# A change to a kernel

A Trainium2 kernel in raw Bass. Each change is traced through the code before it is run; then its result is given, and at the end why.

## The inputs

From the reference program:

~~~python
kernel_name = 'mk_audio_tower_d1_tok_audfeat256_r4_bad35e'
~~~

The reference program's inputs, by name, type and shape:

~~~text
x: float32 [64, 4, 256]
L0_tok_W1: float32 [64, 4]
L0_tok_b1: float32 [64]
L0_tok_W2: float32 [64, 64]
L0_tok_b2: float32 [64]
L0_tok_W3: float32 [64, 4]
L0_tok_b3: float32 [64]
L0_tok_W4: float32 [64, 64]
L0_tok_b4: float32 [64]
L0_attn_Wq: float32 [64, 64]
L0_attn_bq: float32 [64]
L0_attn_Wk: float32 [64, 64]
L0_attn_bk: float32 [64]
L0_attn_Wv: float32 [64, 64]
L0_attn_bv: float32 [64]
L0_attn_Wg: float32 [64, 192]
L0_attn_bg: float32 [192]
L0_attn_input_bias: float32 [64]
L0_attn_norm_scale: float32 [64]
L0_ffn_Wr: float32 [64, 8]
L0_ffn_br: float32 [8]
L0_ffn_W1: float32 [8, 64, 64]
L0_ffn_b1: float32 [8, 64]
L0_ffn_g1: float32 [8, 64]
L0_ffn_be1: float32 [8, 64]
L0_ffn_m1: float32 [8, 64]
L0_ffn_v1: float32 [8, 64]
L0_ffn_W2: float32 [8, 64, 64]
L0_ffn_b2: float32 [8, 64]
L0_ffn_g2: float32 [8, 64]
L0_ffn_be2: float32 [8, 64]
L0_ffn_m2: float32 [8, 64]
L0_ffn_v2: float32 [8, 64]
L0_ffn_Wo: float32 [8, 64, 64]
L0_ffn_bo: float32 [8, 64]
~~~

## The kernel

This version passes the check below. Parts that the changes do not touch are left out, as marked.

~~~python
from contextlib import ExitStack
import concourse.bass as bass
from concourse import mybir
F32 = mybir.dt.float32
ALU = mybir.AluOpType
ACT = mybir.ActivationFunctionType
AX_X = mybir.AxisListType.X
P = 128
D = 64
T = 256
NB = 64
GB = 8
SB = GB // 2
G = NB // GB
PC = SB * T
HC = PC // 2
C = 128
REF = 0.45
E = 8
LN_EXP, LN, EXP_TANH = "natural_log_exp_and_others", "natural_log", "exp_and_others"
EP = E // 2
# ... lines 22 to 24 left out
TOK_EPS, RMS_EPS, BN_EPS = 1e-5, 1e-8, 1e-3
ROWS = ["tok_b1", "tok_b2", "tok_b3", "tok_b4", "bq", "bk", "bv", "bgi", "bgf", "bgo", "input_bias", "norm_scale"]
BN_ROWS = ["b1", "g1", "be1", "m1", "v1", "b2", "g2", "be2", "m2", "v2"]
NM, NV, NBN = 4, len(ROWS), len(BN_ROWS) * EP
SCORE_BANK = (0, 1, 2, 3, 0, 1, 0, 1)
# ... lines 30 to 34 left out
def build(nc, x, tok_W1, tok_b1, tok_W2, tok_b2, tok_W3, tok_b3, tok_W4, tok_b4, Wq, bq, Wk, bk, Wv, bv,
          Wg, bg, input_bias, norm_scale, Wr, br, W1, b1, g1, be1, m1, v1, W2, b2, g2, be2, m2, v2, Wo, bo, out):
    with ExitStack() as ctx:
        def sb(name, shape):
            return ctx.enter_context(nc.sbuf_tensor(name, shape, F32))
        def sem(name):
            return ctx.enter_context(nc.semaphore(name))
        ident = sb("ident", [P, P])
# ... lines 43 to 46 left out
        cols = sb("cols", [P, NV + NBN])
        wac = sb("wac", [4, P])
# ... lines 49 to 57 stand in the diff
        bo_w = sb("bo_w", [E, P])
# ... lines 59 to 64 stand in the diff
        decay_ends = sb("decay_ends", [P, G * GB])
        X = sb("X", [4, GB * T])
        A = sb("A", [P, GB * T])
        CT = sb("CT", [P, PC])
# ... lines 69 to 71 left out
        SQ = sb("SQ", [P, PC])
        XC_IS = sb("XC_IS", [P, PC])
        RS_FS = sb("RS_FS", [P, PC])
        LF_UT = sb("LF_UT", [P, PC])
        LI = sb("LI", [P, PC])
        K_NN = sb("K_NN", [P, PC])
        KZ = sb("KZ", [P, 2, PC])
        Q = sb("Q", [P, PC])
        V = sb("V", [P, PC])
# ... lines 81 to 84 left out
        AT = sb("AT", [P, GB, 3 * C])
        ends = sb("ends", [P, GB])
        lam = sb("lam", [P, GB])
        SQL = sb("SQL", [P, PC])
        RSL = sb("RSL", [P, PC])
# ... lines 90 to 92 left out
        wide_i = ctx.enter_context(nc.sbuf_tensor("wide_i", [1, 1], mybir.dt.int32))
        sel = RSL[:, HC:HC + P]
        vk, m_row, mq = SQL[:, 0:HC], SQL[:, HC:PC], RSL[:, 0:HC]
        mix_rows = SQL[0:NM, 0:P]
        att_rows = SQL[0:NV - NM, 2 * P:3 * P]
# ... lines 98 to 108 stand in the diff
        wx = M[:, 16:32].rearrange("p (t e) -> p t e", t=2)
        wmx, wsm, wrc = M[:, 32:34], M[:, 34:36], M[:, 36:38]
        wt = Q[0:E, 0:T]
# ... lines 112 to 118 stand in the diff
        A3 = A[:, :].rearrange("p (n c) -> p n c", c=T)
        Z3 = Z[:, :].rearrange("p (n c) -> p n c", c=T)
# ... lines 121 to 123 left out
        half = [slice(0, D), slice(D, P)]
        def hs(h):
            return slice(HC * h, HC * h + HC)
        def tc(j):
            return slice(512 * j, 512 * j + 512)
        def rowsof(ap, c=T):
            return ap.rearrange("p (n c) -> p n c", c=c)
        def hh(a, h):
            return HH[:, bass.ds(a * PC + HC * h, HC)]
        def xn2(a, h):
            return XN2[:, bass.ds(a * PC + HC * h, HC)]
# ... lines 135 to 141 left out
        mix_loaded = sem("mix_loaded")
        bn_loaded = sem("bn_loaded")
        att_loaded = sem("att_loaded")
        ffn_loaded = sem("ffn_loaded")
        x_in = sem("x_in")
        w_cleared = sem("w_cleared")
        cleared = sem("cleared")
        id_ready = sem("id_ready")
        mask_ready = sem("mask_ready")
        mats = sem("mats")
        side_ready = sem("side_ready")
        setup_mm = sem("setup_mm")
        setup_out = sem("setup_out")
        derived = sem("derived")
# ... lines 156 to 161 stand in the diff
            "proj_mm", "f_out", "i_out", "k_out", "q_out", "v_out", "o_out", "kz_out",
            "f_abs", "f_exp", "f_log", "lf_out", "li_out", "m_out", "t1_out", "lf2_out", "lg_out",
# ... lines 164 to 166 left out
            "at_mm", "at_out", "ut_mm", "ut_out", "av_mm", "tmp_out", "hr_a", "hr_out", "o_h",
            "sqo_out", "rms_mm", "rms_add", "rr_ln", "rr_out", "y_out", "h2_out",
# ... lines 169 to 175 stand in the diff
                engine.wait_ge(semaphore, count)
        range_min, range_mm, range_all, wide_ready = (sem(n) for n in ("range_min", "range_mm", "range_all", "wide_ready"))
        feat_cleared, hr_cleared = sem("feat_cleared"), sem("hr_cleared")
        rec, bcast_mm = sem("rec"), sem("bcast_mm")
        REC = 7
        ahead = {n: sem("ahead_" + n) for n in ("l1_mm", "h1", "l2_mm", "h2")}
# ... lines 182 to 188 left out
        def plain_pass(engine, turn, prepare=None, again=None):
            engine.wait_ge(wide_ready, 1)
            wide = engine.value_load(wide_i[:, :], min_val=0, max_val=1)
            with engine.If(wide != 0):
                if prepare:
                    prepare()
                with engine.Fori(0, G) as g:
# ... lines 196 to 198 left out
                engine.wait_ge(s["feat_out"], 2 * SB * G)
                if again:
# ... lines 201 to 207 stand in the diff
            engine.dma_start(dst.rearrange("a (t d) -> a t d", t=2),
                             v.rearrange("(a t d) -> a t d", a=n, t=1).to_broadcast([n, 2, D]))\
                .then_inc(loaded, 16)
        block = ctx.enter_context(nc.Block())
        @block.sync
        def _(sp):
            def load_x(g):
                return sp.dma_start(X[:, :].rearrange("d (b l) -> d b l", l=T),
                                    x[bass.ds(g * GB, GB)].rearrange("b d l -> d b l"))
            with nc.allow_non_contiguous_dma(reason="weights of 64 x 4"):
                sp.dma_start(wac[:, 0:D], tok_W1.rearrange("o d -> d o")).then_inc(mix_loaded, 16)
                sp.dma_start(wac[:, D:P], tok_W3.rearrange("o d -> d o")).then_inc(mix_loaded, 16)
            for n, v in (("tok_b1", tok_b1), ("tok_b2", tok_b2), ("tok_b3", tok_b3), ("tok_b4", tok_b4)):
                load_rows(sp, n, v)
            load_x(0).then_inc(x_in, 16)
            sp.wait_ge(mix_loaded, 16 * N_MIX)
            sp.wait_ge(w_cleared, 2)
            for i, w in enumerate((Wg[:, D:2 * D], Wg[:, 0:D], Wk, Wq, Wv, Wg[:, 2 * D:3 * D])):
                for h in range(2):
                    sp.dma_start(wproj[half[h], i, D * h:D * h + D], w).then_inc(att_loaded, 16)
# ... lines 228 to 233 stand in the diff
            sp.wait_ge(wide_ready, 1)
            wide = sp.value_load(wide_i[:, :], min_val=0, max_val=1)
            with sp.If(wide != 0):
                with sp.Fori(0, G) as g:
                    sp.wait_ge(s["ac_mm"], 4 * (g + G))
                    load_x(g).then_inc(x_in, 16)
            ov = out.rearrange("(g s f n) (p r) d -> g s f p n (r d)", g=G, s=2, f=2, n=2, r=2)
            with sp.Fori(0, G) as g:
                for f in range(2):
                    for k in range(2):
                        sp.wait_ge(b["tr_out"], 4 * g + 2 * f + k + 1)
                        sp.dma_start(ov[bass.ds(g, 1), k, f].rearrange("a p n c -> (a p) n c"),
                                     OUTT[f][:, k]).then_inc(stored[f], 16)
            for f in range(2):
                sp.wait_ge(stored[f], 16 * 2 * G)
        @block.gpsimd
        def _(pool):
            nc.gpsimd.memset(w2_raw[:, :], 0.0).then_inc(w_cleared, 1)
            nc.gpsimd.memset(ident[:, :], 0.0).then_inc(id_ready, 1)
            pool.wait_ge(id_ready, 1)
# ... lines 254 to 260 stand in the diff
            nc.gpsimd.memset(M3[:, :, 0:1], 0.0).then_inc(cleared, 1)
            nc.gpsimd.memset(feat[:, :], 0.0).then_inc(cleared, 1)
# ... lines 263 to 265 left out
            pool.wait_ge(mask_ready, 1)
            for c in (0, 2):
# ... lines 268 to 284 stand in the diff
            pool.wait_ge(cleared, 6)
            pool.wait_ge(side_ready, 4)
            def turn(it, att, late, plain=False):
# ... lines 288 to 291 left out
                if att:
# ... lines 293 to 295 left out
                    for k in range(2):
                        nc.gpsimd.tensor_tensor(KZ[:, k, :], K_NN[:, :], side[:, k:k + 1].to_broadcast([P, PC]),
                                                ALU.mult).then_inc(s["kz_out"], 1)
# ... lines 299 to 303 left out
                if att:
# ... lines 305 to 314 left out
                    nc.gpsimd.tensor_tensor(LI[:, :], LI[:, :], NC_[:, :], ALU.add).then_inc(s["ar_out"], 1)
# ... lines 316 to 326 left out
                    nc.gpsimd.tensor_tensor(EO[:, :], EO[:, :], NC_[:, :], ALU.add).then_inc(s["ee_out"], 1)
# ... lines 328 to 335 left out
            with pool.Fori(3, G + 1) as it:
# ... lines 337 to 341 left out
            def clear_feat():
                pool.wait_ge(s["feat_out"], SB * G)
                pool.wait_ge(ahead["h2"], 2 * N_AHEAD)
                nc.gpsimd.memset(feat[:, :], 0.0).then_inc(feat_cleared, 1)
                nc.gpsimd.memset(U3[:, :, 0:1], 0.0).then_inc(feat_cleared, 1)
# ... lines 347 to 360 stand in the diff
            for h in range(2):
                act.dma_start(w2_raw[half[h], D * h:D * h + D], tok_W2).then_inc(mix_loaded, 16)
            act.dma_start(w4_raw.rearrange("o (t d) -> o t d", t=2),
                          tok_W4.rearrange("o (t d) -> o t d", t=1).to_broadcast([D, 2, D])).then_inc(mix_loaded, 16)
            nc.scalar.preload_act_table_set(LN_EXP)
            act.wait_ge(derived, 2)
            def inputs(it, js):
                for i in js:
                    j = JS[i]
                    act.wait_ge(s["ac_mm"], 4 * it + i + 1)
                    nc.scalar.activation(A3[half[0], 2 * j:2 * j + 2, :], rowsof(TB[j][half[0], :]), ACT.Identity,
                                         bias=a_bias[half[0], :]).then_inc(s["a_out"], 1)
                    nc.scalar.activation(A3[half[1], 2 * j:2 * j + 2, ::-1], rowsof(TB[j][half[0], :]), ACT.Identity,
                                         bias=a_bias[half[0], :]).then_inc(s["a_out"], 1)
            def relu(it, k, js):
                for i in js:
                    j = JS[i]
                    act.wait_ge(s["mix_add"], 28 * it + 4 * k + i + 1)
                    nc.scalar.activation(U3[:, 2 * j:2 * j + 2, 1:UW], Z3[:, 2 * j:2 * j + 2, :], ACT.Relu)\
                        .then_inc(s["mix_relu"], 1)
            def last_relu(it, js):
                for i in js:
                    j = JS_LAST[i]
                    act.wait_ge(s["mix_add"], 28 * it + 24 + i + 1)
                    nc.scalar.activation(UF3[half[0], 2 * j:2 * j + 2, 1:T], Z3[half[0], 2 * j:2 * j + 2, 0:T - 1],
                                         ACT.Relu).then_inc(s["uf_out"], 1)
                    nc.scalar.activation(UF3[half[1], 2 * j:2 * j + 2, 0:T - 1],
                                         Z3[half[1], 2 * j:2 * j + 2, T - 2::-1], ACT.Relu).then_inc(s["uf_out"], 1)
            def ahead_step(i, done=0):
                if i < N_AHEAD:
# ... lines 391 to 405 stand in the diff
                last = isinstance(it, int) and it == G
                last_late = isinstance(it, int) and it == G + 1
# ... lines 408 to 534 left out
                if att and not plain:
                    for h in range(2):
                        act.wait_ge(s["ut_mm"], 2 * a + h + 1)
                        nc.scalar.activation(LF_UT[:, hs(h)], QB[h][:, :], ACT.Identity).then_inc(s["ut_out"], 1)
# ... lines 539 to 544 left out
                if att and not plain:
                    act.wait_ge(s["lam_out"], a + 1)
                    for n in range(SB):
                        act.wait_ge(s["av_mm"], SB * a + n + 1)
                        nc.scalar.activation(SQ[:, C * n:C * n + C], QB[n][:, C:2 * C], ACT.Identity,
                                             scale=lam[:, 2 * n:2 * n + 1]).then_inc(s["tmp_out"], 1)
                if att:
                    act.wait_ge(s["ee_out"], a + 1)
                    nc.scalar.activation(EO[:, :], EO[:, :], ACT.Exp, scale=-1.0).then_inc(s["et_out"], 1)
                if mix:
                    for h in range(2):
                        act.wait_ge(s["fin_add"], 2 * it + h + 1)
                        nc.scalar.activation(hh(gm, h), Z[:, hs(h)], ACT.Relu, bias=c_bias).then_inc(s["h1_out"], 1)
# ... lines 558 to 560 left out
            act.wait_ge(setup_out, 5)
            for i, n in enumerate(("v1", "v2")):
# ... lines 563 to 572 stand in the diff
            plain_pass(act, turn, again=ahead_step)
            for t in range(2):
# ... lines 575 to 600 stand in the diff
            for _ in range(N_WARM):
                pe.matmul(QB[0][:, 0:P], ident[:, :], ident[:, :], start=True, stop=True)
            pe.wait_ge(mix_loaded, 16 * N_MIX)
            pe.transpose(TB[0][:, 0:P], w2_raw, ident[:, :]).then_inc(setup_mm, 1)
            pe.transpose(TB[1][:, 0:D], w4_raw, ident[0:D, 0:D]).then_inc(setup_mm, 1)
            pe.transpose(TB[2][:, 0:NM], mix_rows, ident[0:NM, 0:NM]).then_inc(setup_mm, 1)
            pe.wait_ge(setup_out, 3)
            pe.wait_ge(cleared, 6)
            def inputs(it, js):
                for j in js:
                    pe.matmul(TB[j][:, :], wac[:, :], X[:, tc(j)], start=True, stop=True).then_inc(s["ac_mm"], 1)
# ... lines 612 to 630 left out
            def scores(a, bs):
                for bb in bs:
                    k, n = bb // SB, bb % SB
                    bank = QB[SCORE_BANK[bb]]
# ... lines 635 to 645 left out
            def values(a, n):
# ... lines 647 to 650 left out
                for c, w in ((0, T), (1, C)):
                    for k in range(2):
                        mm = pe.matmul(QB[n][half[k], T * c:T * c + w],
                                       LF_UT[:, C * (2 * n + c) + D * k:C * (2 * n + c) + D * k + D],
                                       AT[:, SB * k + n, T * c:T * c + w], start=True, stop=True)
                mm.then_inc(s["av_mm"], 1)
            def final(it, h):
                pe.wait_ge(s["uf_out"], 8 * it + 4 * h + 4)
                for k in range(2):
# ... lines 660 to 680 stand in the diff
                last = isinstance(it, int) and it == G
                last_late = isinstance(it, int) and it == G + 1
                if plain:
                    settle(pe, it, mix, att, late)
                if mix:
                    pe.wait_ge(x_in, 16 * it + 16)
                    after(pe, s["mix_add"], 28 * it)
# ... lines 688 to 767 left out
                if att and not plain:
                    for h in range(2):
                        pe.wait_ge(s["u_out"], 2 * a + h + 1)
                        pe.wait_ge(s["at_out"], GB * a + 6 + h + 1)
                        for c in range(4):
                            mm = pe.transpose(QB[h][:, C * c:C * c + C], V[:, HC * h + C * c:HC * h + C * c + C],
# ... lines 774 to 800 left out
            pe.wait_ge(att_loaded, 16 * N_ATT)
            pe.transpose(QB[2][:, 0:NV - NM], att_rows, ident[0:NV - NM, 0:NV - NM]).then_inc(setup_mm, 1)
            pe.wait_ge(bn_loaded, 16 * N_BN)
            pe.transpose(QB[3][:, 0:NBN], bn_rows, ident[0:NBN, 0:NBN]).then_inc(setup_mm, 1)
            pe.wait_ge(setup_out, 5)
            pe.wait_ge(mats, 9)
            turn(1, True, True, False)
# ... lines 808 to 814 stand in the diff
            pe.transpose(QB[0][0:1, 0:P], wide_f[:, 0:1], ident[:, :]).then_inc(range_mm, 1)
# ... lines 816 to 820 left out
            pe.wait_ge(bn_ready, 8)
            for t in range(2):
                pe.matmul(QB[t][:, 0:E], feat[:, P * t:P * t + P], wr[:, :], start=True, stop=False)
                pe.matmul(QB[t][:, 0:E], ones_row[:, :], br_row[:, :], start=False, stop=True)\
                    .then_inc(b["lg_mm"], 1)
            pe.wait_ge(ahead["h2"], 2 * N_AHEAD)
            for t in range(2):
                pe.wait_ge(b["wb"], t + 1)
                for p in range(EP):
                    mm = pe.matmul(TB[p][:, P * t:P * t + P], wb[:, t, P * p:P * p + P], ident[:, :],
                                   start=True, stop=True)
            mm.then_inc(b["w_mm"], 1)
# ... lines 833 to 896 stand in the diff
                for h in range(2):
                    nc.vector.memset(side[half[h], k:k + 1], float(h == k)).then_inc(side_ready, 1)
            for m, v in ((mean_mat, 1.0 / D), (sum_mat, 1.0)):
                for h in range(2):
                    nc.vector.memset(m[half[h], D * h:D * h + D], v).then_inc(mats, 1)
                    nc.vector.memset(m[half[h], D * (1 - h):D * (1 - h) + D], 0.0).then_inc(mats, 1)
            dve.wait_ge(mats, 8)
            dve.wait_ge(id_ready, 2)
            nc.vector.tensor_tensor(center_mat[:, :], ident[:, :], mean_mat[:, :], ALU.subtract).then_inc(mats, 1)
            for i, (dst, src) in enumerate(((w2T[:, :], TB[0][:, 0:P]), (w4T[:, :], TB[1][:, 0:D]),
                                            (cols[:, 0:NM], TB[2][:, 0:NM]))):
                dve.wait_ge(setup_mm, i + 1)
                nc.vector.tensor_copy(dst, src).then_inc(setup_out, 1)
            dve.wait_ge(setup_out, 3)
            nc.vector.tensor_tensor(a_bias, col("tok_b1"), col("tok_b2"), ALU.add).then_inc(derived, 1)
            nc.vector.scalar_tensor_tensor(out=c_bias, in0=col("tok_b4"), scalar=2.0, in1=col("tok_b3"),
                                           op0=ALU.mult, op1=ALU.add).then_inc(derived, 1)
            dve.wait_ge(cleared, 6)
            dve.wait_ge(mask_ready, 3)
            def add(it, k, js):
                for i, j in enumerate(js):
                    dve.wait_ge(s["mix_mm"], 28 * it + 4 * k + i + 1)
                    nc.vector.tensor_tensor(Z[:, tc(j)], TB[j][:, :], A[:, tc(j)], ALU.add).then_inc(s["mix_add"], 1)
# ... lines 920 to 1099 left out
            nc.vector.tensor_copy(cols[:, NM:NV], QB[2][:, 0:NV - NM]).then_inc(setup_out, 1)
# ... lines 1101 to 1103 left out
            nc.vector.tensor_scalar(neg_bf, col("bgf"), -1.0, None, ALU.mult).then_inc(derived, 1)
            nc.vector.tensor_scalar(bias_i, col("bgi"), col("input_bias"), 0.1, ALU.add, ALU.mult).then_inc(derived, 1)
            nc.vector.tensor_scalar(neg_bo, col("bgo"), -1.0, None, ALU.mult).then_inc(derived, 1)
            nc.vector.tensor_scalar(out_scale, col("norm_scale"), RMS_SCALE ** 0.5, None, ALU.mult)\
# ... lines 1108 to 1111 left out
            for i, (gn, bn, mn) in enumerate((("g1", "b1", "m1"), ("g2", "b2", "m2"))):
                nc.vector.tensor_tensor(bn_s[:, i, :], bn_s[:, i, :], bn_cols(gn), ALU.mult).then_inc(bn_ready, 1)
                nc.vector.tensor_tensor(bn_t[:, i, :], bn_cols(bn), bn_cols(mn), ALU.subtract).then_inc(bn_ready, 1)
            dve.wait_ge(bn_ready, 4)
            nc.vector.tensor_tensor(bn_t[:, :, :], bn_t[:, :, :], bn_s[:, :, :], ALU.mult).then_inc(bn_ready, 1)
# ... lines 1117 to 1123 stand in the diff
                turn(it, True, True, True)
            turn(G, False, True, True)
# ... lines 1126 to 1133 left out
            for t in range(2):
                dve.wait_ge(b["lg_mm"], t + 1)
                nc.vector.tensor_reduce(wmx[:, t:t + 1], QB[t][:, 0:E], AX_X, ALU.max).then_inc(b["mx"], 1)
            dve.wait_ge(b["mx"], 2)
            nc.vector.tensor_scalar(wmx, wmx, -1.0, None, ALU.mult).then_inc(b["nmx"], 1)
# ... lines 1139 to 1141 left out
            for t in range(2):
                nc.vector.tensor_scalar(wn[:, t, :], wx[:, t, :], wrc[:, t:t + 1], None, ALU.mult)\
                    .then_inc(b["wn"], 1)
            for t in range(2):
                dve.wait_ge(b["wn"], t + 1)
# ... lines 1147 to 1196 stand in the diff
        "ffn_m1", "ffn_v1", "ffn_W2", "ffn_b2", "ffn_g2", "ffn_be2", "ffn_m2", "ffn_v2", "ffn_Wo", "ffn_bo"]
def kernel(**inputs):
# ... lines 1199 to 1211 left out
~~~

## The check

Each version is built for the chip and then run in the instruction-level simulator with its race detector on. The run must end, and the outputs must be finite and agree with the reference within bounds. A version can fail by a data race, a semaphore race, a deadlock, NaN or inf, wrong values, a read of memory that it has not written, or a refusal by the build. The simulator fills memory that was never written with NaN and refuses most reads of bytes that still belong to an earlier tile. The race detector takes semaphore waits and drains, with what follows from them, as order. Queue order serves between TensorE's matmuls and transposes, except in the row-tile case below; on another engine it does not order a compute instruction's write after an earlier compute instruction's read, whatever the distance. It also counts as data races, when nothing orders them, two engines on one PSUM bank and 32-partition quadrant, reads included; two matmuls from different row tiles of one tiling mode into one bank and quadrant; and two Pool instructions in which different Q7 cores both read or both write the same 16 partitions, the cores being counted from each operand's start partition. A wait on an engine's compute instruction covers its earlier compute instructions. Most reads of SBUF or PSUM bytes last written under another tensor's name are refused, padding included.

## Change 1, to the kernel above

~~~diff
--- before.py
+++ after.py
@@ -49,9 +49,11 @@
         w2T = sb("w2T", [P, P])
         w4T = sb("w4T", [P, D])
         wproj = sb("wproj", [P, 6, P])
-        fw1 = sb("fw1", [P, 2, EP, P])
+        fw1 = sb("fw1", [P, EP, P])
         fw2 = sb("fw2", [P, EP, P])
         fwo = sb("fwo", [P, EP, D])
+        fwo_sw = sb("fwo_sw", [P, EP, D])
+        fwo_t = sb("fwo_t", [P, EP, P])
         wr = sb("wr", [P, E])
         br_row = sb("br_row", [1, E])
         ones_row = sb("ones_row", [1, P])
@@ -59,6 +61,8 @@
         col2 = sb("col2", [P, 8])
         bn_s = sb("bn_s", [P, 2, EP])
         bn_t = sb("bn_t", [P, 2, EP])
+        t2_pos = sb("t2_pos", [P, 2, EP])
+        t2_neg = sb("t2_neg", [P, 2, EP])
         HH = sb("HH", [P, NB // 2 * T])
         XN2 = sb("XN2", [P, NB // 2 * T])
         feat = sb("feat", [P, T])
@@ -98,11 +102,12 @@
         bn_rows = SQL[0:NBN, P:2 * P]
         w2_raw = RSL[:, 0:P]
         w4_raw = RSL[0:D, P:2 * P]
+        g_rows, v_rows = XN2[:, 6 * PC:7 * PC], XN2[:, 7 * PC:8 * PC]
         H1 = [A[:, 0:1024].rearrange("p (s c) -> p s c", s=2), A[:, 1024:2048].rearrange("p (s c) -> p s c", s=2)]
         H2 = [Z[:, 0:1024].rearrange("p (s c) -> p s c", s=2), Z[:, 1024:2048].rearrange("p (s c) -> p s c", s=2)]
         H2_AHEAD = [CT[:, :], Z[:, 1024:2048], U[:, 0:1024], KZ[:, 0, :], KZ[:, 1, :], RS_FS[:, :], Z[:, 0:1024]]
         H2_AHEAD = [v.rearrange("p (s c) -> p s c", s=2) for v in H2_AHEAD]
-        WM = AT[:, 0:4, 0:T]
+        WM = [AT[:, 0:4, 0:T], AT[:, 4:8, 0:T]]
         BOW = LF_UT[:, 0:T]
         wb = K_NN[:, :].rearrange("p (t c) -> p t c", t=2)
         wn = M[:, 0:16].rearrange("p (t e) -> p t e", t=2)
@@ -112,7 +117,8 @@
         R1 = [SQ[:, 0:512], SQ[:, 512:1024]]
         RES = [XC_IS[:, 0:512], XC_IS[:, 512:1024]]
         OUTT = [V[:, 512 * f:512 * f + 512].rearrange("p (s n c) -> p s n c", s=2, n=2) for f in range(2)]
-        TB = [ctx.enter_context(nc.psum_tensor(f"TB{j}", [P, 512], F32)) for j in range(4)]
+        TBALL = ctx.enter_context(nc.psum_tensor("TB", [P, 2048], F32))
+        TB = [TBALL[:, 512 * j:512 * j + 512] for j in range(4)]
         QB = [ctx.enter_context(nc.psum_tensor(f"QB{j}", [P, 512], F32)) for j in range(4)]
         U3 = U[:, :].rearrange("p (n c) -> p n c", c=UW)
         UF3 = UF[:, :].rearrange("p (n c) -> p n c", c=UW)
@@ -156,6 +162,12 @@
         bn_ln = sem("bn_ln")
         bn_rs = sem("bn_rs")
         bn_ready = sem("bn_ready")
+        rows_loaded = sem("rows_loaded")
+        rows_ln = sem("rows_ln")
+        rows_rs = sem("rows_rs")
+        rows_out = sem("rows_out")
+        t2_ready = sem("t2_ready")
+        folded = sem("folded")
         s = {n: sem(n) for n in (
             "ac_mm", "a_out", "c_out", "u0_out", "mix_relu", "mix_mm", "mix_add", "uf_out", "fin_mm", "fin_add", "h1_out",
             "lnc_mm", "sq_out", "xc_out", "var_mm", "rs_ln", "rs_out", "xn_out",
@@ -169,7 +181,7 @@
             "l2c_mm", "sq2_out", "xc2_out", "var2_mm", "rs2_ln", "rs2_out", "xn2_out", "feat_out")}
         b = {n: sem("b_" + n) for n in (
             "lg_mm", "mx", "nmx", "ex", "rc", "wn", "wb", "w_mm", "w_out", "wt_mm", "wt_out", "bo_mm", "bo_out",
-            "l1_mm", "h1", "l2_mm", "h2", "hw", "l3_mm", "res_a", "res", "tr_mm", "tr_out")}
+            "ws_out", "l1_mm", "h1", "l2_mm", "h2", "hw", "l3_mm", "res_a", "res", "tr_mm", "tr_out")}
         stored = [sem("b_stored0"), sem("b_stored1")]
         def after(engine, semaphore, count):
             if not isinstance(count, int) or count > 0:
@@ -201,7 +213,7 @@
                     for i in range(N_AHEAD + 1):
                         again(i, N_AHEAD)
         N_AHEAD = 2 * EP - 1
-        N_MIX, N_ATT, N_FFN, N_BN = NM + 5, 18, 11, len(BN_ROWS)
+        N_MIX, N_ATT, N_FFN, N_BN = NM + 5, 18, 13, len(BN_ROWS)
         def load_rows(engine, name, v):
             i, n = ROWS.index(name), 3 if v is bg else 1
             dst, loaded = (mix_rows[i:i + n, :], mix_loaded) if i < NM else (att_rows[i - NM:i - NM + n, :], att_loaded)
@@ -228,6 +240,11 @@
             for n, v in (("bq", bq), ("bk", bk), ("bv", bv), ("bgi", bg), ("input_bias", input_bias),
                          ("norm_scale", norm_scale)):
                 load_rows(sp, n, v)
+            for dst, vs in ((v_rows, (v1, v2)), (g_rows, (g1, g2))):
+                for i, v in enumerate(vs):
+                    sp.dma_start(dst[:, 512 * i:512 * i + 512],
+                                 v.rearrange("(a e) h -> a (e h)", a=1).to_broadcast([P, E * D]))\
+                        .then_inc(rows_loaded, 16)
             with sp.Fori(1, G) as g:
                 sp.wait_ge(s["ac_mm"], 4 * g)
                 load_x(g).then_inc(x_in, 16)
@@ -254,7 +271,6 @@
             nc.gpsimd.affine_select(out=ident[:, :], in_=ident[:, :], compare_op=ALU.not_equal, fill=1.0, base=0,
                                     pattern=[[-1, P]], channel_multiplier=1).then_inc(id_ready, 1)
             nc.gpsimd.memset(wproj[:, :, :], 0.0).then_inc(w_cleared, 1)
-            nc.gpsimd.memset(fw1[:, :, :, :], 0.0).then_inc(w_cleared, 1)
             nc.gpsimd.memset(fw2[:, :, :], 0.0).then_inc(w_cleared, 1)
             nc.gpsimd.memset(U3[:, :, 0:1], 0.0).then_inc(cleared, 1)
             nc.gpsimd.memset(UF[:, :], 0.0).then_inc(cleared, 1)
@@ -268,17 +284,18 @@
                 v = causal[:, C * c:C * c + C]
                 nc.gpsimd.affine_select(out=v, in_=v, compare_op=ALU.is_ge, fill=0.0, base=0,
                                         pattern=[[1, C]], channel_multiplier=-1).then_inc(mask_ready, 1)
-            pool.wait_ge(w_cleared, 4)
+            pool.wait_ge(w_cleared, 3)
             for i, v in enumerate((b1, g1, be1, m1, v1, b2, g2, be2, m2, v2)):
                 pool.dma_start(bn_rows[i * EP:(i + 1) * EP, :],
                                v.rearrange("(p e) h -> p (e h)", e=2)).then_inc(bn_loaded, 16)
             w2v = W2.rearrange("(p two) h k -> two h p k", two=2)
             wov = Wo.rearrange("(p two) h d -> two h p d", two=2)
             for h in range(2):
-                pool.dma_start(fw1[half[h], h, :, :].rearrange("d p (e h) -> d (p e) h", e=2),
+                pool.dma_start(fw1[half[h], :, :].rearrange("d p (e h) -> d (p e) h", e=2),
                                W1.rearrange("e d h -> d e h")).then_inc(ffn_loaded, 16)
                 pool.dma_start(fw2[half[h], :, D * h:D * h + D], w2v[h]).then_inc(ffn_loaded, 16)
                 pool.dma_start(fwo[half[h], :, :], wov[h]).then_inc(ffn_loaded, 16)
+                pool.dma_start(fwo_sw[half[1 - h], :, :], wov[h]).then_inc(ffn_loaded, 16)
                 pool.dma_start(wr[half[h], :], Wr).then_inc(ffn_loaded, 16)
                 pool.dma_start(bo_w[:, D * h:D * h + D], bo).then_inc(ffn_loaded, 16)
             pool.dma_start(br_row[:, :], br.rearrange("(a e) -> a e", a=1)).then_inc(ffn_loaded, 16)
@@ -347,14 +364,10 @@
                 pool.wait_ge(feat_cleared, 2)
             plain_pass(pool, plain_turn, clear_feat)
             pool.wait_ge(b["bo_out"], 1)
-            def residual(g):
-                for f in range(2):
-                    after(pool, b["res"], 2 * g - 1 + f)
-                    nc.gpsimd.tensor_tensor(rowsof(R1[f]), rowsof(hh(g, f)),
-                                            BOW.unsqueeze(1).to_broadcast([P, 2, T]), ALU.add).then_inc(b["res_a"], 1)
-            residual(0)
-            with pool.Fori(1, G) as g:
-                residual(g)
+            for F in range(2 * G):
+                after(pool, b["res"], F - 1)
+                nc.gpsimd.tensor_tensor(rowsof(R1[F % 2]), rowsof(HH[:, HC * F:HC * F + HC]),
+                                        BOW.unsqueeze(1).to_broadcast([P, 2, T]), ALU.add).then_inc(b["res_a"], 1)
         @block.scalar
         def _(act):
             act.wait_ge(w_cleared, 1)
@@ -391,15 +404,13 @@
                     for k in range(2):
                         act.wait_ge(ahead["l1_mm"], 2 * (done + i) + k + 1)
                         nc.scalar.activation(H1[i % 2][:, k, :], TB[k][:, :], ACT.Relu,
-                                             bias=bn_t[:, 0, i % EP:i % EP + 1],
-                                             scale=bn_s[:, 0, i % EP:i % EP + 1]).then_inc(ahead["h1"], 1)
+                                             bias=bn_t[:, 0, i % EP:i % EP + 1]).then_inc(ahead["h1"], 1)
                 if i > 0:
                     j = i - 1
                     for k in range(2):
                         act.wait_ge(ahead["l2_mm"], 2 * (done + j) + k + 1)
                         nc.scalar.activation(H2_AHEAD[j][:, k, :], TB[2 + k][:, :], ACT.Relu,
-                                             bias=bn_t[:, 1, j % EP:j % EP + 1],
-                                             scale=bn_s[:, 1, j % EP:j % EP + 1]).then_inc(ahead["h2"], 1)
+                                             bias=t2_pos[:, k, j % EP:j % EP + 1]).then_inc(ahead["h2"], 1)
             def turn(it, mix, att, late, plain=False):
                 a, l = it - 1, it - 2
                 gm, ga, gl = (it - G, a - G, l - G) if plain else (it, a, l)
@@ -563,10 +574,14 @@
                 nc.scalar.activation(bn_s[:, i, :], bn_cols(n), ACT.Ln, bias=BN_EPS).then_inc(bn_ln, 1)
             act.wait_ge(bn_ln, 2)
             nc.scalar.activation(bn_s[:, :, :], bn_s[:, :, :], ACT.Exp, scale=-0.5).then_inc(bn_rs, 1)
+            act.wait_ge(rows_loaded, 64)
+            nc.scalar.activation(v_rows, v_rows, ACT.Ln, bias=BN_EPS).then_inc(rows_ln, 1)
+            act.wait_ge(rows_ln, 1)
+            nc.scalar.activation(v_rows, v_rows, ACT.Exp, scale=-0.5).then_inc(rows_rs, 1)
             turn(2, True, True, True)
             with act.Fori(3, G) as it:
                 turn(it, True, True, True)
-            act.wait_ge(bn_ready, 7)
+            act.wait_ge(t2_ready, 5)
             turn(G, False, True, True)
             turn(G + 1, False, False, True)
             ahead_step(7)
@@ -575,26 +590,17 @@
                 act.wait_ge(b["nmx"], 1)
                 nc.scalar.activation(wx[:, t, :], QB[t][:, 0:E], ACT.Exp, bias=wmx[:, t:t + 1],
                                      accum_out=wsm[:, t:t + 1]).then_inc(b["ex"], 1)
-            def h1(g, t):
+            act.wait_ge(b["w_mm"], 1)
+            for e in range(2):
+                nc.scalar.activation(WM[1][half[1 - e], :, :],
+                                     TBALL[half[e], :].rearrange("p (m c) -> p m c", c=512)[:, :, 0:T],
+                                     ACT.Identity).then_inc(b["ws_out"], 1)
+            for t in range(N_AHEAD, 2 * EP * G):
+                i = t - N_AHEAD
                 for k in range(2):
-                    act.wait_ge(b["l1_mm"], 16 * g + 2 * t + k + 1)
-                    count = 1 + 2 * N_AHEAD if isinstance(g, int) and k == 0 else 1
-                    nc.scalar.activation(H1[t % 2][:, k, :], TB[k][:, :], ACT.Relu, bias=bn_t[:, 0, t % EP:t % EP + 1],
-                                         scale=bn_s[:, 0, t % EP:t % EP + 1]).then_inc(b["h1"], count)
-            def h2(g, t):
-                for k in range(2):
-                    act.wait_ge(b["l2_mm"], 16 * g + 2 * t + k + 1)
-                    nc.scalar.activation(H2[t % 2][:, k, :], TB[2 + k][:, :], ACT.Relu,
-                                         bias=bn_t[:, 1, t % EP:t % EP + 1],
-                                         scale=bn_s[:, 1, t % EP:t % EP + 1]).then_inc(b["h2"], 1)
-            def experts(g):
-                for t in range(2 * EP):
-                    h1(g, t)
-                    h2(g, t - 1)
-            h1(0, N_AHEAD)
-            with act.Fori(1, G) as g:
-                experts(g)
-            h2(G - 1, 2 * EP - 1)
+                    act.wait_ge(b["l1_mm"], 2 * i + k + 1)
+                    nc.scalar.activation(H1[t % 2][:, k, :], TB[k][:, :], ACT.Relu,
+                                         bias=bn_t[:, 0, t % EP:t % EP + 1]).then_inc(b["h1"], 1)
         @block.tensor
         def _(pe):
             pe.wait_ge(id_ready, 2)
@@ -660,21 +666,26 @@
                     n = SB * k + 2 * h
                     mm = pe.matmul(TB[h][half[k], :], w4T[:, :], UF3[:, n:n + 2, 0:T], start=True, stop=True)
                 mm.then_inc(s["fin_mm"], 1)
+            def experts_in(t, banks, done):
+                for k in range(2):
+                    c = HC * (t // EP)
+                    pe.matmul(banks[k][:, :], fw1[half[k], t % EP, :], XN2[half[k], c:c + HC], start=True, stop=True)\
+                        .then_inc(done, 1)
+            def experts_mid(t, banks, done):
+                for k in range(2):
+                    for e in range(2):
+                        mm = pe.matmul(banks[k][half[e ^ k], :], fw2[half[e], t % EP, D * e:D * e + D],
+                                       H1[t % 2][half[e], k, :], start=True, stop=True)
+                    mm.then_inc(done, 1)
             def ahead_step(i, done=0):
-                for k in range(2):
-                    if i < N_AHEAD:
-                        if done + i > 0:
-                            pe.wait_ge(ahead["h1"], 2 * (done + i))
-                        pe.matmul(TB[k][:, :], fw1[:, k, i % EP, :], xn2(0, i // EP), start=True, stop=True)\
-                            .then_inc(ahead["l1_mm"], 1)
-                for k in range(2):
-                    if i > 0:
-                        j = i - 1
-                        pe.wait_ge(ahead["h1"], 2 * (done + j) + k + 1)
-                        if done + j > 0:
-                            pe.wait_ge(ahead["h2"], 2 * (done + j))
-                        pe.matmul(TB[2 + k][:, :], fw2[:, j % EP, :], H1[j % 2][:, k, :], start=True, stop=True)\
-                            .then_inc(ahead["l2_mm"], 1)
+                if i < N_AHEAD:
+                    after(pe, ahead["h1"], 2 * (done + i))
+                    experts_in(i, TB[0:2], ahead["l1_mm"])
+                if i > 0:
+                    j = i - 1
+                    pe.wait_ge(ahead["h1"], 2 * (done + j) + 2)
+                    after(pe, ahead["h2"], 2 * (done + j))
+                    experts_mid(j, TB[2:4], ahead["l2_mm"])
             def turn(it, mix, att, late, plain=False):
                 a, l = it - 1, it - 2
                 gm, ga, gl = (it - G, a - G, l - G) if plain else (it, a, l)
@@ -808,7 +819,7 @@
             turn(2, True, True, True)
             with pe.Fori(3, G) as it:
                 turn(it, True, True, True)
-            pe.wait_ge(ffn_loaded, 16 * N_FFN)
+            pe.wait_ge(folded, 2)
             turn(G, False, True, True)
             turn(G + 1, False, False, True)
             pe.wait_ge(range_min, 1)
@@ -833,64 +844,59 @@
             for t in range(2):
                 mm = pe.transpose(QB[2][0:E, P * t:P * t + P], wn[:, t, :], ident[:, :])
             mm.then_inc(b["wt_mm"], 1)
-            pe.wait_ge(b["wt_out"], 1)
-            pe.matmul(QB[3][:, 0:T], bo_w[:, :], wt, start=True, stop=True).then_inc(b["bo_mm"], 1)
-            pe.wait_ge(b["w_out"], EP)
-            pe.wait_ge(b["bo_out"], 1)
-            def l1(g, t):
+            pe.wait_ge(b["w_out"], 1)
+            pe.wait_ge(b["ws_out"], 2)
+            def bias_out():
+                pe.wait_ge(b["wt_out"], 1)
+                pe.wait_ge(folded, 3)
+                pe.matmul(QB[3][:, 0:T], bo_w[:, :], wt, start=True, stop=False)
+                for p in range(EP):
+                    mm = pe.matmul(QB[3][:, 0:T], fwo_t[:, p, :], WM[0][:, p, :], start=False, stop=(p == EP - 1))
+                mm.then_inc(b["bo_mm"], 1)
+            def l1(t):
+                i = t - N_AHEAD
+                after(pe, b["h1"], 2 * i)
+                experts_in(t, TB[0:2], b["l1_mm"])
+            def l2(t):
+                i = t - N_AHEAD
+                pe.wait_ge(b["h1"], 2 * i + 2)
+                if i > 1:
+                    pe.wait_ge(b["hw"], 2 * t - 2)
+                experts_mid(t, (TB[2:4], QB[2:4])[t % 2], b["l2_mm"])
+            def l3(t):
+                F, p = t // EP, t % EP
+                if p == 0:
+                    after(pe, b["res"], F)
+                pe.wait_ge(b["hw"], 2 * t + 2)
+                src = H2_AHEAD[t] if t < N_AHEAD else H2[t % 2]
                 for k in range(2):
-                    if not isinstance(g, int):
-                        pe.wait_ge(b["h1"], 16 * g + 2 * t)
-                    count = 1 + 2 * N_AHEAD if isinstance(g, int) and k == 0 else 1
-                    pe.matmul(TB[k][:, :], fw1[:, k, t % EP, :], xn2(g, t // EP), start=True, stop=True)\
-                        .then_inc(b["l1_mm"], count)
-            def l2(g, t):
-                for k in range(2):
-                    pe.wait_ge(b["h1"], 16 * g + 2 * t + k + 1)
-                    pe.wait_ge(b["h2"], 16 * g + 2 * t)
-                    pe.matmul(TB[2 + k][:, :], fw2[:, t % EP, :], H1[t % 2][:, k, :], start=True, stop=True)\
-                        .then_inc(b["l2_mm"], 1)
-            def l3(g, t):
-                f, p = t // EP % 2, t % EP
-                if p == 0:
-                    after(pe, b["res"], 2 * g - 1 + f)
-                pe.wait_ge(b["hw"], 16 * g + 2 * t + 2)
-                src = H2_AHEAD[t] if isinstance(g, int) and g == 0 and t < N_AHEAD else H2[t % 2]
-                for k in range(2):
-                    mm = pe.matmul(QB[f][half[k], :], fwo[:, p, :], src[:, k, :],
+                    mm = pe.matmul(QB[0][half[k], :], (fwo, fwo_sw)[k][:, p, :], src[:, k, :],
                                    start=(p == 0), stop=(p == EP - 1))
                 if p == EP - 1:
                     mm.then_inc(b["l3_mm"], 1)
-                return mm
-            def turn_out(g, f):
-                pe.wait_ge(b["res"], 2 * g + f + 1)
-                after(pe, b["tr_out"], 4 * g - 2 + 2 * f)
+            def turn_out(F):
+                pe.wait_ge(b["res"], F + 1)
+                after(pe, b["tr_out"], 2 * F)
                 for n in range(2):
                     for r in range(2):
-                        mm = pe.transpose(QB[2 + f][:, P * (2 * n + r):P * (2 * n + r) + P],
-                                          RES[f][:, T * n + r:T * n + T:2], ident[:, :])
+                        mm = pe.transpose(QB[1][:, P * (2 * n + r):P * (2 * n + r) + P],
+                                          RES[F % 2][:, T * n + r:T * n + T:2], ident[:, :])
                 mm.then_inc(b["tr_mm"], 1)
-            def experts(g):
-                for t in range(2 * EP):
-                    l1(g, t)
-                    l2(g, t - 1)
-                    l3(g, t - 2)
-                    if t == 3:
-                        turn_out(g - 1, 1)
-                    if t == EP + 3:
-                        turn_out(g, 0)
-            l1(0, N_AHEAD)
-            l3(0, 0).then_inc(b["l2_mm"], 2 * N_AHEAD)
-            l3(0, 1).then_inc(b["h2"], 2 * N_AHEAD)
-            for t in range(2, 2 * EP - 2):
-                l3(0, t)
-            turn_out(0, 0)
-            with pe.Fori(1, G) as g:
-                experts(g)
-            l2(G - 1, 2 * EP - 1)
-            l3(G - 1, 2 * EP - 2)
-            l3(G - 1, 2 * EP - 1)
-            turn_out(G - 1, 1)
+            N_T = 2 * EP * G
+            l1(N_AHEAD)
+            bias_out()
+            for t in range(N_AHEAD - 1):
+                l3(t)
+            pe.wait_ge(b["bo_out"], 1)
+            for t in range(N_AHEAD + 1, N_T + 2):
+                if t < N_T:
+                    l1(t)
+                if t - 1 < N_T:
+                    l2(t - 1)
+                l3(t - 2)
+                if t % EP == 3:
+                    turn_out((t - 2) // EP - 1)
+            turn_out(2 * G - 1)
         @block.vector
         def _(dve):
             for k in range(2):
@@ -1117,7 +1123,24 @@
             dve.wait_ge(bn_ready, 5)
             for i, ben in enumerate(("be1", "be2")):
                 nc.vector.tensor_tensor(bn_t[:, i, :], bn_t[:, i, :], bn_cols(ben), ALU.add).then_inc(bn_ready, 1)
+            dve.wait_ge(bn_ready, 7)
+            for e in range(2):
+                for k in range(2):
+                    nc.vector.tensor_copy(t2_pos[half[e ^ k], k, :], bn_t[half[e], 1, :]).then_inc(t2_ready, 1)
+            dve.wait_ge(t2_ready, 4)
+            nc.vector.tensor_scalar(t2_neg[:, :, :], t2_pos[:, :, :], -1.0, None, ALU.mult).then_inc(t2_ready, 1)
             dve.wait_ge(ffn_loaded, 16 * N_FFN)
+            dve.wait_ge(rows_rs, 1)
+            nc.vector.tensor_tensor(v_rows, v_rows, g_rows, ALU.mult).then_inc(rows_out, 1)
+            dve.wait_ge(rows_out, 1)
+            for i, w in enumerate((fw1, fw2)):
+                w = w[:, :, :].rearrange("q p c -> q (p c)")
+                nc.vector.tensor_tensor(w, w, v_rows[:, 512 * i:512 * i + 512], ALU.mult).then_inc(folded, 1)
+            for p in range(EP):
+                mm = nc.vector.tensor_scalar(fwo_t[:, p, :].rearrange("q (t d) -> q t d", t=2),
+                                             fwo[:, p, :].unsqueeze(1).to_broadcast([P, 2, D]),
+                                             bn_t[:, 1, p:p + 1], None, ALU.mult)
+            mm.then_inc(folded, 1)
             nc.vector.tensor_scalar(wr[:, :], wr[:, :], 1.0 / NB, None, ALU.mult).then_inc(bn_ready, 1)
             turn(2, True, True, True)
             with dve.Fori(3, G) as it:
@@ -1147,50 +1170,55 @@
                 nc.vector.tensor_copy(wb[:, t, :].rearrange("p (e c) -> p e c", c=D),
                                       wn[:, t, :].unsqueeze(2).to_broadcast([P, E, D])).then_inc(b["wb"], 1)
             dve.wait_ge(b["w_mm"], 1)
-            for p in range(EP):
-                nc.vector.tensor_copy(WM[:, p, :], TB[p][:, 0:T]).then_inc(b["w_out"], 1)
+            nc.vector.tensor_copy(WM[0], TBALL[:, :].rearrange("p (m c) -> p m c", c=512)[:, :, 0:T])\
+                .then_inc(b["w_out"], 1)
             dve.wait_ge(b["wt_mm"], 1)
             nc.vector.tensor_copy(wt, QB[2][0:E, 0:T]).then_inc(b["wt_out"], 1)
-            dve.wait_ge(b["bo_mm"], 1)
-            nc.vector.tensor_copy(BOW, QB[3][:, 0:T]).then_inc(b["bo_out"], 1)
-            def weigh(g, t):
-                run_ahead = isinstance(g, int) and g == 0 and t < N_AHEAD
+            dve.wait_ge(b["w_out"], 1)
+            dve.wait_ge(b["ws_out"], 2)
+            def weigh(t):
+                if t >= N_AHEAD:
+                    bank, v, op = (TB[2:4], QB[2:4])[t % 2], H2[t % 2], ALU.max
+                else:
+                    bank, v, op = None, H2_AHEAD[t], ALU.add
                 for k in range(2):
-                    if run_ahead:
+                    if t < N_AHEAD:
                         dve.wait_ge(ahead["h2"], 2 * t + k + 1)
                     else:
-                        dve.wait_ge(b["h2"], 16 * g + 2 * t + k + 1)
-                    v = rowsof((H2_AHEAD[t] if run_ahead else H2[t % 2])[:, k, :])
-                    nc.vector.tensor_tensor(v, v, WM[:, t % EP, :].unsqueeze(1).to_broadcast([P, 2, T]), ALU.mult)\
-                        .then_inc(b["hw"], 1)
-            def finish(g, f):
-                dve.wait_ge(b["l3_mm"], 2 * g + f + 1)
-                dve.wait_ge(b["res_a"], 2 * g + f + 1)
-                after(dve, b["tr_mm"], 2 * g - 1 + f)
-                nc.vector.tensor_tensor(RES[f], QB[f][:, :], R1[f], ALU.add).then_inc(b["res"], 1)
-            def token_major(g, f):
-                dve.wait_ge(b["tr_mm"], 2 * g + f + 1)
-                dve.wait_ge(stored[f], 32 * g)
+                        dve.wait_ge(b["l2_mm"], 2 * (t - N_AHEAD) + k + 1)
+                    nc.vector.scalar_tensor_tensor(out=rowsof(v[:, k, :]), in0=rowsof(bank[k] if bank else v[:, k, :]),
+                                                   scalar=t2_neg[:, k, t % EP:t % EP + 1],
+                                                   in1=WM[k][:, t % EP, :].unsqueeze(1).to_broadcast([P, 2, T]),
+                                                   op0=op, op1=ALU.mult).then_inc(b["hw"], 1)
+            def finish(F):
+                dve.wait_ge(b["l3_mm"], F + 1)
+                dve.wait_ge(b["res_a"], F + 1)
+                after(dve, b["tr_mm"], F - 1)
+                nc.vector.tensor_tensor(RES[F % 2], QB[0][:, :], R1[F % 2], ALU.add).then_inc(b["res"], 1)
+            def token_major(F):
+                dve.wait_ge(b["tr_mm"], F + 1)
+                after(dve, stored[F % 2], 32 * (F // 2))
                 for k in range(2):
-                    nc.vector.tensor_copy(OUTT[f][:, k].rearrange("p n (r d) -> p (n r) d", r=2),
-                                          QB[2 + f][:, :].rearrange("p (m k d) -> p m k d", k=2, d=D)[:, :, k, :])\
+                    nc.vector.tensor_copy(OUTT[F % 2][:, k].rearrange("p n (r d) -> p (n r) d", r=2),
+                                          QB[1][:, :].rearrange("p (m k d) -> p m k d", k=2, d=D)[:, :, k, :])\
                         .then_inc(b["tr_out"], 1)
-            def experts(g, first=False):
-                for t in range(2 * EP):
-                    weigh(g, t)
-                    if t == 1 and not first:
-                        finish(g - 1, 1)
-                    if t == 3 and not first:
-                        token_major(g - 1, 1)
-                    if t == EP + 1:
-                        finish(g, 0)
-                    if t == EP + 3:
-                        token_major(g, 0)
-            experts(0, True)
-            with dve.Fori(1, G) as g:
-                experts(g)
-            finish(G - 1, 1)
-            token_major(G - 1, 1)
+            for t in range(2 * EP):
+                weigh(t)
+                if t == 1:
+                    dve.wait_ge(b["bo_mm"], 1)
+                    nc.vector.tensor_copy(BOW, QB[3][:, 0:T]).then_inc(b["bo_out"], 1)
+                if t == EP:
+                    finish(0)
+                if t == EP + 2:
+                    token_major(0)
+            for t in range(2 * EP, 2 * EP * G):
+                weigh(t)
+                if t % EP == 0:
+                    finish(t // EP - 1)
+                if t % EP == 2:
+                    token_major(t // EP - 1)
+            finish(2 * G - 1)
+            token_major(2 * G - 1)
 _INS = ["x", "tok_W1", "tok_b1", "tok_W2", "tok_b2", "tok_W3", "tok_b3", "tok_W4", "tok_b4",
         "attn_Wq", "attn_bq", "attn_Wk", "attn_bk", "attn_Wv", "attn_bv", "attn_Wg", "attn_bg",
         "attn_input_bias", "attn_norm_scale", "ffn_Wr", "ffn_br", "ffn_W1", "ffn_b1", "ffn_g1", "ffn_be1",
~~~

### Trace

1. The hunks in order.
 - Buffers: `fw1` shrinks to [P, EP, P]. `fwo_sw`, `fwo_t`, `t2_pos` and `t2_neg` are new. `g_rows`/`v_rows` are XN2 columns 6144:8192. `WM` becomes two views of AT. TB0..3 become slices of one tensor, `TBALL`.
 - Semaphores: `rows_*`, `t2_ready`, `folded` and `ws_out` are new. `N_FFN` goes from 11 to 13.
 - sync: four broadcast row loads.
 - Pool: one memset goes, the `w_cleared` wait becomes 3, `fwo_sw` loads are added, and the residual loop is unrolled.
 - ACT: scale operands go; the rows get Ln/Exp; `ws_out` copies appear; the expert loop keeps h1 only.
 - PE: half-row matmuls, `bias_out`, unrolled l1/l2/l3/turn_out.
 - DVE: `t2` copies, folding, one `w_out` copy, weigh from PSUM, unrolled finish/token_major.

2. Load counts. Pool's `h` loop issues fw1, fw2, fwo, fwo_sw, wr and bo_w, six each, so 12, and `br_row` makes 13. That equals `N_FFN`. The memsets on `w_cleared` are w2_raw, wproj and fw2, so 3. The sync wait of 2 still covers wproj, the second of them. `fw1` needs no memset, since both halves are filled by DMA over 4 x 128 columns. Closed.

3. Space. `fw1` loses 2048 bytes per partition; fwo_sw adds 1024, fwo_t 2048, and the t2 pair 64. The net growth is 1088 bytes, and the total cannot be formed from the printed lines.

4. Row folding. Four DMAs of 16 make 64, and ACT waits `rows_loaded, 64`, a full count. Ln, then Exp after `rows_ln`; DVE waits `rows_rs, 1`, which also covers g_rows through ACT's wait. Column p*128 + e*64 + h of fw1 and fw2 equals (2p+e)*64 + h of the flattened vector, so the scale lands on the right unit. The later xn2 writes into these columns stand in left-out lines; the printed lines show no conflict.

5. Algebra. With s folded into W2, relu(x+t) = max(x,-t)+t. For t below 7, ACT gives relu(x+t2_pos) and weigh adds `t2_neg`; otherwise weigh takes max(bank, t2_neg). Both are multiplied by WM, and the missing t*w term enters through `fwo_t` in `bias_out`, where WM[0] holds the unswapped experts. For k=1 the expert halves are swapped in the bank, in t2_pos, in WM[1] and in fwo_sw alike. The values agree.

6. Row tiles. `experts_in` writes bank k from row half k only. `experts_mid` writes bank k at `half[e ^ k]` from row half e, so the two row tiles of one bank use different quadrants, the same ones each trip. No row-tile conflict.

7. `t2_neg` is read by DVE, which itself waited only `t2_ready, 4`. ACT waits `t2_ready, 5` before turn G, and DVE waits on ACT's later `ahead["h2"]`. That chain closes it.

8. Evacuation of the mixing weights. PE's `mm.then_inc(b["w_mm"], 1)` releases two engines. ACT: `act.wait_ge(b["w_mm"], 1)`, then for e=0 it reads `TBALL[half[e], :]` over columns 0:256 of all four banks, partitions 0-63, and for e=1 partitions 64-127. DVE: `dve.wait_ge(b["w_mm"], 1)`, then `nc.vector.tensor_copy(WM[0], TBALL[:, :]...)` reads the same four banks on all 128 partitions. Is one of them ordered behind the other?

9. ACT's last earlier wait on DVE is `nmx`, well before the copy. ACT does not wait on `w_out` before its copies. DVE waits `ws_out, 2` only after it has issued its copy. PE waits on both, but that orders only what PE does afterwards. So ACT and DVE reads of banks TB0..TB3, quadrants 0-3, are unordered and start from the same increment. The Trainium skill's PSUM page says two engines on one bank and quadrant collide, ScalarE-read with VectorE-read included, and the check counts reads too. The different SBUF destinations, AT 0:4 and 4:8, do not help. This is a data race.

10. Bank reuse in the expert phase. l2(7) takes QB[2:4]: QB2 was read before `wt_out`, QB3 before `bo_out`, and PE waits for both. l2(8) takes TB[2:4], free after `w_out` and `ws_out`. From i=2, `hw, 2t-2` covers weigh(t-2). H1 is safe, because l1(t) is issued after l2(t-2) and ACT waits on l1(t). Closed.

11. Output transposes. N_T = 64. PE runs l1(7), bias_out, l3(0) to l3(5), waits `bo_out`, then t = 8 to 65 with `if t % EP == 3: turn_out((t - 2) // EP - 1)`. At t=11 this gives F = 9//4 - 1 = 1; at t=15, F=2; at t=63, F=14; the tail gives 15. Which line issues F=0? It would need t=7, and the loop starts at 8. The old `turn_out(0, 0)` is removed and nothing stands in its place.

12. Consequence. DVE at t = EP+2 = 6 runs weigh(6), then `token_major(0)`, which waits `b["tr_mm"], 1`. PE meanwhile gets through t=8: l3(6) needs hw 14, which weigh(6) gives. At t=9, l3(7) needs hw 16, that is weigh(7), which DVE never reaches. PE therefore never arrives at turn_out(1). DVE and PE wait on each other, a certain deadlock on every schedule.

13. Residual on Pool: `after(pool, b["res"], F - 1)` frees R1[F % 2] after finish(F-2), which is the right reader. No further fault.

14. Weighing. Two faults stand. The ACT/DVE reads of the TB banks come right after `w_mm`, before any l1 or l3 of the final phase, since PE waits for both copies first. The missing turn_out(0) stalls only later, once weigh(6) is done. Both hold on every schedule, but the bank conflict is met first in the run. The forecast is a data race on PSUM, with the deadlock as what would follow.

Verdict before the run: it fails with a data race (chance of passing: 2 in 100).

### Result

The version failed with a data race.

~~~text
PsumBankConflict: PSUM bank conflict (core 0): Activation READ(TB) and the earlier DVE READ(TB) both use PSUM bank 0, partitions 0-31, and nothing orders them: the earlier instruction is DVE instruction #832 and engine Activation is only synchronized with DVE instructions through #831.
Prior Instruction I-5674 : DVE TensorCopy wait:S[b_w_mm]>=1 out=[dt.float32@AT_set:[[3072, 128], [384, 4], [1, 256]]] in=[dt.float32@TB_set:[[2048, 128], [512, 4], [1, 256]]]  update:S[b_w_out]++1
Current Instruction I-1822 : ACT Activation wait:S[b_w_mm]>=1 out=[dt.float32@AT_set+198144:[[3072, 64], [384, 4], [1, 256]]] in=[dt.float32@TB_set:[[2048, 64], [512, 4], [1, 256]], 0, 1, 0] func=ActivationFunctionType.Identity  update:S[b_ws_out]++1
~~~

## Trying a fix

Steps 8 and 9: I-5674 is DVE's copy into `WM[0]`, I-1822 ACT's `e=0` copy, both released by `b_w_mm`. ACT must wait for `b["w_out"]`, which is DVE's #832. Steps 11 and 12: `turn_out(0)` is missing, so it is issued before t=8.

~~~diff
--- before.py
+++ after.py
@@ -591,5 +591,5 @@
                 nc.scalar.activation(wx[:, t, :], QB[t][:, 0:E], ACT.Exp, bias=wmx[:, t:t + 1],
                                      accum_out=wsm[:, t:t + 1]).then_inc(b["ex"], 1)
-            act.wait_ge(b["w_mm"], 1)
+            act.wait_ge(b["w_out"], 1)
             for e in range(2):
                 nc.scalar.activation(WM[1][half[1 - e], :, :],
@@ -889,4 +889,5 @@
                 l3(t)
             pe.wait_ge(b["bo_out"], 1)
+            turn_out(0)
             for t in range(N_AHEAD + 1, N_T + 2):
                 if t < N_T:
~~~

`w_out` follows DVE's read, which itself waited for `w_mm`, so ACT's reads gain an order without a cycle. `turn_out(0)` needs `res` 1, which DVE gives after weigh(4), before token_major(0) at t=6 waits for `tr_mm` 1. The counts then reach 16 transposes. Left-out accesses to the reused buffers and the numerical result of the folding remain untested, which is the main risk. Chance of passing: 86 in 100.

The patched version passed the check.

The pass confirms that the two hunks together suffice; neither was run alone, so the `turn_out(0)` hunk rests on the recount, and the patched version was not run on a chip. The `w_out` wait cures the collision: ScalarE reads the TB banks only after VectorE. It gives up the overlap of the two copies. VectorE waiting for `ws_out` 2 before its copy would also order them.

## Why change 1 failed

The deciding rule, in the check and on the Trainium skill's PSUM page, counts two engines on one bank and quadrant even when both only read. Before the change only VectorE copied the mixing weights out of these banks.

A run on a chip could go wrong too: the page reports status 1004 and wrong data for ScalarE and VectorE reads that overlap in time.

The trace in hindsight. Steps 8 and 9 decided it. Step 4 left later XN2 writes to left-out lines, and step 3 could not form the space total; the build did go through.

Steps 11 and 12 also found the missing `turn_out(0)`. Recounted, that deadlock holds by the code but was not run, since the bank conflict came first, as step 14 ranked it. The patched version issues `turn_out(0)` before the loop, so it lacks this fault.

To carry over. When a change splits the evacuation of PSUM banks between ScalarE and VectorE, check that the two reads are ordered or use different bank-quadrants; a common producer semaphore does not order them. When a loop is unrolled with an offset start, recount which calls its first index drops.
